# A change to a kernel

A Trainium2 kernel in raw Bass. Each change is traced through the code before it is run; then its result is given, and at the end why.

## The kernel

This version passes the check below. Parts that the changes do not touch are left out, as marked.

~~~python
import concourse.bass as bass
from concourse import mybir
from contextlib import ExitStack
import numpy as np
F32, BF16, F16, I32 = mybir.dt.float32, mybir.dt.bfloat16, mybir.dt.float16, mybir.dt.int32
ALU, ACT, AX = mybir.AluOpType, mybir.ActivationFunctionType, mybir.AxisListType
P = 128
N_NODES, N_EDGES = 3125, 53125
NT = -(-N_NODES // P)
# ... lines 10 to 17 stand in the diff
CHAINS = 8
EU = EROWS // CHAINS
# ... lines 20 to 32 stand in the diff
def table_row(t):
    return (t + (1 if t >= DUMMY // P else 0)) * P
MANY_SEMS = 100
class Mem:
    past = []
    def __init__(self, nc, name):
        self.nc, self.name, self.stack, self.sems = nc, name, ExitStack(), []
    def __enter__(self):
        self.stack.__enter__()
        return self
    def __exit__(self, *a):
        self.past.extend(self.sems)
# ... lines 45 to 49 left out
    def sb(self, name, shape, dt=F32):
        return self.stack.enter_context(self.nc.sbuf_tensor(f"{self.name}_{name}", shape, dt))
# ... lines 52 to 56 left out
def build_constants(nc, c):
    with Mem(nc, "cst") as m:
        made, seen = m.sem("made"), m.sem("seen")
        with nc.Block() as block:
            @block.gpsimd
            def _(pool):
                pool.iota(c.lane_f[:, :], pattern=[[0, 1]], base=0, channel_multiplier=1,
                          allow_small_or_imprecise_dtypes=True).then_inc(made, 1)
                pool.iota(c.iota_f[:, :], pattern=[[1, WIN]], base=0, channel_multiplier=0,
# ... lines 66 to 75 left out
                pool.affine_select(out=c.order_bias[:, :], in_=c.order_bias[:, :], compare_op=ALU.is_gt, fill=-2.0,
                                   base=0, pattern=[[1, P]], channel_multiplier=-1).then_inc(made, 1)
                pool.affine_select(out=c.before[:, :], in_=c.before[:, :], compare_op=ALU.is_gt, fill=0.0,
                                   base=0, pattern=[[1, P]], channel_multiplier=-1).then_inc(made, 1)
            @block.vector
            def _(dve):
# ... lines 82 to 91 left out
                dve.tensor_scalar(c.half_lane_f[:, :], c.lane_f[:, :], float(P // 2), -float(P // 2), ALU.is_ge, ALU.mult).then_inc(seen, 1)
                dve.tensor_scalar(c.tile_row[:, :], c.iota_f[:, 0:NT], float(DUMMY // P), None, ALU.is_ge).then_inc(seen, 1)
# ... lines 94 to 97 left out
                dve.tensor_scalar(c.tile_row[:, :], c.tile_row[:, :], float(P), None, ALU.mult).then_inc(seen, 1)
def load_edges(nc, c, src_in, dst_in, ends, part_b, stored, x_in, x_all, x_loaded, w_loads, w_loaded):
    full = EROWS - 1
    rest = N_EDGES - full * ROWE
    ready = 96
    with Mem(nc, "le") as m:
        turn = [[m.ps(f"turn{i}{k}", [P, EX, P]) for k in range(3)] for i in range(2)]
        raw = [m.sb(f"raw{i}", [EROWS, ROWE], I32) for i in range(2)]
        cut = [m.sb(f"cut{i}", [EROWS, 4, ROWE], I32) for i in range(2)]
# ... lines 107 to 111 left out
        with nc.Block() as block:
            @block.sync
            def _(sp):
# ... lines 115 to 117 left out
                for i, src in enumerate((src_in, dst_in)):
                    sp.dma_start(raw[i][ready:full, :], src[ready * ROWE:full * ROWE].rearrange("(p e) -> p e", e=ROWE)).then_inc(edges_in[i], 16)
                    sp.dma_start(raw[i][full:EROWS, 0:rest], src[full * ROWE:N_EDGES].rearrange("(p e) -> p e", p=1)).then_inc(edges_in[i], 16)
# ... lines 121 to 133 left out
            def _(dve):
# ... lines 135 to 137 left out
                for i in range(2):
                    dve.wait_ge(edges_in[i], 48)
                    dve.tensor_single_scalar(cut[i][:, 0, :], raw[i][:, :], P - 1, ALU.bitwise_and).then_inc(cut_done[i], 1)
                    dve.tensor_single_scalar(cut[i][:, 3, :], raw[i][:, :], 7, ALU.logical_shift_right).then_inc(cut_done[i], 1)
                    dve.tensor_single_scalar(cut[i][:, 1, :], raw[i][:, :], P // 2 - 1, ALU.bitwise_and).then_inc(cut_done[i], 1)
                    dve.tensor_single_scalar(cut[i][:, 2, :], raw[i][:, :], 6, ALU.logical_shift_right).then_inc(cut_done[i], 1)
                    dve.tensor_scalar(above[i][:, :], raw[i][:, :], float(DUMMY), float(P), ALU.is_ge, ALU.mult).then_inc(valued[i], 1)
                    dve.wait_ge(valued[i], 1)
                    dve.scalar_tensor_tensor(part_f[i][:, 2, :], above[i][:, :], -float(DUMMY), raw[i][:, :], ALU.add, ALU.add).then_inc(valued[i], 1)
                    dve.wait_ge(valued[i], 2)
                    dve.scalar_tensor_tensor(part_f[i][:, 2, :], raw[i][:, :], float(NPAD), part_f[i][:, 2, :],
# ... lines 149 to 181 left out
def build_neighbour_table(nc, c, g, x_in=None, x_rows=None):
    XC = EX * CHAINS
    with Mem(nc, f"ix{g.name}") as m:
# ... lines 185 to 189 left out
        cum = m.sb("cum", [P, 3, NT + 1])
        rounds_f = m.sb("rounds_f", [P, 2, NT])
        ohs = m.sem("ohs")
        def one_hots(eng, u, done):
            eng.tensor_tensor(oh_lo[:, bass.ds(u, 1), :, :].rearrange("p a t l -> p (a t) l"),
                              g.lo_c[:, bass.ds(u, 1), :, :].rearrange("p a x q -> p (a x q)").unsqueeze(2).to_broadcast([P, XC, P]),
                              c.iota_b[:, :].unsqueeze(1).to_broadcast([P, XC, P]), ALU.is_equal).then_inc(done, 1)
            eng.tensor_tensor(oh_hi[:, bass.ds(u, 1), :, :].rearrange("p a t l -> p (a t) l"),
                              g.hi_c[:, bass.ds(u, 1), :, :].rearrange("p a x q -> p (a x q)").unsqueeze(2).to_broadcast([P, XC, NT]),
                              c.iota_b[:, 0:NT].unsqueeze(1).to_broadcast([P, XC, NT]), ALU.is_equal).then_inc(done, 1)
        with Mem(nc, f"ixa{g.name}") as a:
# ... lines 201 to 203 left out
            counts = a.sb("counts", [P, XC, NT])
            deg, cls = a.sb("deg", [P, NT]), a.sb("cls", [P, NT])
            oh_cls = a.sb("oh_cls", [P, NT, P], BF16)
            equal = a.sb("equal", [P, NT, NT])
            within = a.sb("within", [P, NT])
            upto = a.sb("upto", [P, P + 1])
            sel = a.sb("sel", [P, NT, P])
            rank = a.sb("rank", [P, NT])
            rank_i = a.sb("rank_i", [P, 3, NT], I32)
            rank_f = a.sb("rank_f", [P, 2, NT])
            oh_lane = a.sb("oh_lane", [P, NT, P], BF16)
            oh_tile = a.sb("oh_tile", [P, NT, NT])
# ... lines 216 to 222 stand in the diff
                                   "based", "halved", "lanes_set"))
            with nc.Block() as block:
                @block.vector
                def _(dve):
                    n = [0]
                    def step(ins):
                        n[0] += 1
                        ins.then_inc(chain, 1)
                        dve.wait_ge(chain, n[0])
                    with dve.Fori(0, EU) as u:
                        one_hots(dve, u, ohs)
                    dve.wait_ge(g.hist_done, EU)
                    dve.tensor_copy(counts[:, :, :].rearrange("p (b c) t -> p b (c t)", b=2), hist[:, :, 0:XC // 2 * NT]).then_inc(counted, 1)
                    dve.wait_ge(counted, 1)
                    step(dve.tensor_reduce(deg[:, :], counts[:, :, :].rearrange("p c t -> p t c"), AX.X, ALU.add))
                    step(dve.tensor_scalar(deg[:, 0:NT - 1], deg[:, 0:NT - 1], 1.0, None, ALU.max))
                    step(dve.tensor_scalar(deg[0:N_NODES - (NT - 1) * P, NT - 1:NT], deg[0:N_NODES - (NT - 1) * P, NT - 1:NT], 1.0, None, ALU.max))
                    step(dve.tensor_scalar(cls[:, :], deg[:, :], -1.0, -float(P - 1), ALU.mult, ALU.max))
                    step(dve.tensor_scalar(cls[:, :], cls[:, :], float(P - 1), None, ALU.add))
# ... lines 242 to 246 left out
                    step(dve.tensor_reduce(within[:, :], equal[:, :, :], AX.X, ALU.add))
# ... lines 248 to 252 left out
                    step(dve.tensor_reduce(rank[:, :], sel[:, :, :], AX.X, ALU.add))
                    step(dve.tensor_tensor(rank[:, :], rank[:, :], within[:, :], ALU.add))
                    step(dve.tensor_copy(rank_i[:, 0, :], rank[:, :]))
                    step(dve.tensor_single_scalar(rank_i[:, 1, :], rank_i[:, 0, :], P - 1, ALU.bitwise_and))
                    step(dve.tensor_single_scalar(rank_i[:, 2, :], rank_i[:, 0, :], 7, ALU.logical_shift_right))
# ... lines 258 to 262 left out
                    dve.tensor_reduce(sdeg[:, :], by_tile[:, :, :].rearrange("p s t -> p t s"), AX.X, ALU.max).then_inc(maxed, 1)
# ... lines 264 to 266 left out
                    dve.tensor_scalar(oh_val[:, 1, :, :], oh_tile[:, :, :], c.lane_f[:, 0:1], None, ALU.mult).then_inc(valued, 1)
                    dve.wait_ge(maxed, 2)
                    step(dve.tensor_scalar(rounds_i[:, 3, :], mdeg[:, :], 1.0, 2.0, ALU.add, ALU.max))
                    step(dve.tensor_single_scalar(rounds_i[:, 0, :], rounds_i[:, 3, :], 1, ALU.logical_shift_right))
                    step(dve.tensor_copy(within[:, :], rounds_i[:, 0, :]))
                    step(dve.memset(cum[:, :, 0:1], 0.0))
                    step(dve.tensor_tensor_scan(cum[:, 0, 1:NT + 1], c.ones[:, 0:NT], within[:, :], 0.0, ALU.mult, ALU.add))
                    step(dve.tensor_tensor(by_tile[:, :, :], oh_tile[:, :, :],
                                           cum[:, 0, 0:NT].unsqueeze(1).to_broadcast([P, NT, NT]), ALU.mult))
                    step(dve.tensor_reduce(base_of[:, :], by_tile[:, :, :], AX.X, ALU.add))
                    step(dve.tensor_scalar(base_of[:, :], base_of[:, :], 2.0, None, ALU.mult))
# ... lines 278 to 290 stand in the diff
                    dve.wait_ge(sums, 1)
                    step(dve.tensor_copy(g.order[:, :], order_ps[:, :]))
                    dve.wait_ge(halved, 1)
                    step(dve.tensor_tensor(start[:, :, :], start[:, :, :], fixed[:, :, 0, :], ALU.subtract))
                @block.gpsimd
                def _(pool):
                    pool.memset(start[:, 0, :], 0.0).then_inc(started, 1)
                    pool.wait_ge(counted, 1)
                    for k in range(1, XC):
                        pool.wait_ge(started, k)
                        pool.tensor_tensor(start[:, k, :], start[:, k - 1, :], counts[:, k - 1, :], ALU.add).then_inc(started, 1)
# ... lines 302 to 337 left out
        with Mem(nc, f"ixb{g.name}") as b:
# ... lines 339 to 344 left out
            snap = b.sb("snap", [P, EX, CHAINS, NT], F16)
            earlier = b.sb("earlier", [P, 2, CHAINS, P], F16)
            pick = b.sb("pick", [P, 2, CHAINS, 2, NT])
            pos, reached, reach_sum = b.sb("pos", [P, 2]), b.sb("reached", [P, 2, NT]), b.sb("reach_sum", [P, 2])
            entry = b.sb("entry", [P, 2, 2], I32)
            lo_in, key_in = b.sem("lo_in"), b.sem("key_in")
            listing, list_ready, list_out = b.sem("listing"), b.sem("list_ready"), b.sem("list_out")
# ... lines 352 to 359 left out
            def row_loop(eng, row):
                row(0, 0, 0, True)
                with eng.Fori(0, EU // 2) as i:
                    for k in (1, 2):
                        row(i * 2 + k, k % 2, i, False)
            with nc.Block() as block:
                @block.sync
                def _(sp):
                    digits = lambda h, r, n: kp[h, :, bass.ds(r, 1), :].rearrange("q a e -> (q a) e").unsqueeze(0).to_broadcast([n, CHAINS, ROWE])
                    def load_low(r):
                        sp.dma_start(parts_bc[:, 0, :, :], digits(0, r, P)).then_inc(lo_in, 16)
                    def load_key(r):
                        for h in range(2):
                            sp.dma_start(parts_bc[h * P // 2:(h + 1) * P // 2, 1, :, :], digits(1 + h, r, P // 2)).then_inc(key_in, 16)
                    load_low(0)
                    load_key(0)
                    wins = sp.value_load(g.counts[0:1, 2:3], min_val=1, max_val=MAX_WIN)
                    with sp.Fori(0, wins) as w:
# ... lines 378 to 389 stand in the diff
                        load_low((r + 1) % EU)
                        sp.wait_ge(ohT_ready, r * 2 + 2)
                        sp.sem_inc(g.passed, 1)
                        load_key((r + 1) % EU)
                    sp.wait_ge(list_out, wins * 16 + 32)
                    sp.sem_inc(g.passed, 1)
                @block.scalar
                def _(act):
                    act.wait_ge(run_set, 2)
                    act.sem_inc(earlier_ready, 2)
                    with act.Fori(0, EU) as u:
                        for x in range(EX):
                            s = u * EX + (x + 1)
                            k = x % 2
                            act.activation(snap[:, x, :, :], of_x(run, x).rearrange("p (q t) -> p q t", t=NT), ACT.Copy).then_inc(snapped, 1)
# ... lines 405 to 407 left out
                def _(dve):
                    def list_entries(n, k, tile_cum, col_cum, cols):
                        dve.wait_ge(listing, n)
                        dve.tensor_scalar(reached[:, 0, :], tile_cum, pos[:, k:k + 1], None, ALU.is_le).then_inc(listing, 1)
                        dve.tensor_scalar(reached[:, 1, :], col_cum, pos[:, k:k + 1], None, ALU.is_le).then_inc(listing, 1)
                        dve.wait_ge(listing, n + 2)
                        dve.tensor_tensor(reached[:, 1, :], reached[:, 1, :], cols, ALU.mult).then_inc(listing, 1)
                        dve.wait_ge(listing, n + 3)
                        dve.tensor_reduce(reach_sum[:, :], reached[:, :, :], AX.X, ALU.add).then_inc(listing, 1)
                        dve.wait_ge(listing, n + 4)
                    def write_entries(k):
                        dve.tensor_scalar(entry[:, k, 0:1], reach_sum[:, 0:1], float(NT - 1), None, ALU.min).then_inc(list_ready, 1)
                        dve.tensor_tensor(entry[:, k, 1:2], reach_sum[:, 1:2], pos[:, k:k + 1], ALU.add).then_inc(list_ready, 1)
                    wins = dve.value_load(g.counts[0:1, 2:3], min_val=1, max_val=MAX_WIN)
                    dve.sem_inc(list_out, 16)
                    dve.tensor_scalar(pos[:, 0:1], c.lane_f[:, :], float(ROUNDS), None, ALU.mult).then_inc(listing, 1)
                    dve.tensor_scalar(pos[:, 1:2], c.lane_f[:, :], float(TAIL_ROUNDS), None, ALU.mult).then_inc(listing, 1)
                    with dve.Fori(0, wins) as w:
                        list_entries(w * 5 + 2, 0, cum[:, 1, 1:NT + 1], cum[:, 1, 1:NT + 1], rounds_f[:, 1, :])
# ... lines 427 to 433 stand in the diff
                    def low_one_hots(rk, r):
                        dve.wait_ge(lo_in, r * 16 + 16)
                        dve.tensor_scalar(ohT_lo[:, rk, :, :], parts_bc[:, 0, :, :], c.lane_f[:, 0:1], None, ALU.is_equal).then_inc(ohT_ready, 1)
                    def key_one_hots(rk, r):
                        dve.wait_ge(key_in, r * 32 + 32)
                        dve.tensor_scalar(ohT_key[:, rk, :, :], parts_bc[:, 1, :, :], c.half_lane_f[:, 0:1], None, ALU.is_equal).then_inc(ohT_ready, 1)
                    def pick_places(u, x, n):
                        k = x % 2
                        dve.wait_ge(found_ready, n)
                        oh = oh_hi[:, bass.ds(u, 1), x * CHAINS:(x + 1) * CHAINS, :].rearrange("p a t l -> p (a t) l")
                        dve.tensor_tensor(pick[:, k, :, :, :], found[:, k, 0:2 * XW].rearrange("p (q r t) -> p q r t", r=2, t=NT),
                                          oh.unsqueeze(2).to_broadcast([P, CHAINS, 2, NT]), ALU.mult).then_inc(picked, 1)
                    def sum_places(u, x, n):
                        k = x % 2
                        dve.wait_ge(picked, n)
                        dve.tensor_reduce(place[:, bass.ds(u, 1), x, :, :].rearrange("p a q r -> p (a q) r"),
                                          pick[:, k, :, :, :].rearrange("p q r t -> p (q r) t"), AX.X, ALU.add).then_inc(reduced, 1)
# ... lines 451 to 468 left out
                def _(pe):
# ... lines 470 to 476 left out
                    def find(uk, x, n):
# ... lines 478 to 481 left out
                        for q in range(CHAINS):
# ... lines 483 to 485 left out
                            pe.matmul(out[:, 0:NT], tl, snap[:, x, q, :], start=False, stop=False, skip_group_check=True)
# ... lines 487 to 493 left out
                    def row(u, uk, i, first):
                        for x in range(EX):
# ... lines 496 to 501 left out
                            elif not first:
# ... lines 503 to 510 left out
        with Mem(nc, f"ixc{g.name}") as d:
            window = d.ps("window", [P, WIN])
# ... lines 513 to 516 left out
            oh_c = [d.sb(f"oh_c{k}", [P, WIN], F16) for k in range(RING)]
            table_i = d.sb("table_i", [P, WIN], I32)
            if x_in is not None:
                x_ordered, row_f, row_i = d.sb("x_ordered", [P, 2 * GROUP, D]), d.sb("row_f", [P, 2, NT]), d.sb("row_i", [P, NT], I32)
# ... lines 521 to 525 left out
            with nc.Block() as block:
                @block.vector
                def _(dve):
                    dve.sem_inc(seq, 2)
                    if x_in is not None:
                        dve.tensor_copy(row_f[:, 0, :], g.order[:, :]).then_inc(row_known, 1)
                        dve.wait_ge(row_known, 1)
                        dve.tensor_scalar(row_f[:, 1, :], row_f[:, 0, :], float(DUMMY + P), -float(P), ALU.is_ge, ALU.mult).then_inc(row_known, 1)
# ... lines 534 to 537 left out
                    wins = dve.value_load(g.counts[0:1, 2:3], min_val=1, max_val=MAX_WIN)
                    with dve.Fori(0, wins) as w:
# ... lines 540 to 549 left out
                        dve.tensor_scalar(table_i[:, :], window[:, :], float(DUMMY), None, ALU.add).then_inc(g.window_ready, 1)
                        dve.tensor_scalar(place[:, :, :, :, 0], place[:, :, :, :, 0], -float(WIN), None, ALU.add).then_inc(seq, 1)
# ... lines 552 to 570 left out
                def _(act):
                    wins = act.value_load(g.counts[0:1, 2:3], min_val=1, max_val=MAX_WIN)
# ... lines 573 to 580 left out
                def _(pe):
                    pe.sem_inc(summed, RING)
                    wins = pe.value_load(g.counts[0:1, 2:3], min_val=1, max_val=MAX_WIN)
# ... lines 584 to 594 left out
                def _(sp):
                    sp.sem_inc(stored, 16)
                    wins = sp.value_load(g.counts[0:1, 2:3], min_val=1, max_val=MAX_WIN)
                    with sp.Fori(0, wins) as w:
                        sp.wait_ge(g.window_ready, w + 2)
                        sp.sem_inc(g.passed, 1)
                        sp.dma_start(g.neighbours[:, bass.ds(w * WIN, WIN)], table_i[:, :]).then_inc(stored, 16)
# ... lines 602 to 607 left out
def each_tile(eng, body, peel=1):
    with eng.Fori(0, (NT - peel) // 2) as i:
# ... lines 610 to 633 left out
def normalise(dve, out, x, mean, inv, t):
    if isinstance(t, int):
        return dve.tensor_scalar(out, x[:, t, :], mean[:, t, 0:1], inv[:, t:t + 1], ALU.subtract, ALU.mult)
    return dve.tensor_scalar(out, x[:, bass.ds(t, 1), :].rearrange("p a f -> p (a f)"),
                             mean[:, bass.ds(t, 1), 0:1].rearrange("p a f -> p (a f)"), inv[:, bass.ds(t, 1)],
                             ALU.subtract, ALU.mult)
# ... lines 640 to 650 left out
def project(nc, c, name, weights, bias, n_out, banks, a=None, norm=None, take_dve=None, store=None, n_stores=0, load=None,
            scatter=None):
    with Mem(nc, name) as m:
# ... lines 654 to 662 left out
        def stage(eng, t, s):
            eng.wait_ge(turned, t + 1)
            if norm is not None:
                normalise(eng, rows[:, s, :], *norm, t).then_inc(staged, 1)
                return
            if load is not None:
                eng.wait_ge(tiles_in, t + 1)
            eng.activation(rows[:, s, :], a[:, bass.ds(t, 1), :].rearrange("p a f -> p (a f)"), ACT.Copy).then_inc(staged, 1)
# ... lines 671 to 734 left out
                dve.sem_inc(taken, 2)
                def tile(t, s):
                    if norm is not None and not (isinstance(t, int) and t + 2 >= NT):
                        stage(dve, t + 2, s)
                    dve.wait_ge(multiplied, t + 3)
                    take_dve(dve, t, prod[:, s, :, :]).then_inc(taken, 1)
                if norm is not None:
                    for t in range(2):
                        stage(dve, t, t)
                each_tile(dve, tile, peel=3)
def attend(nc, c, g, name, heads, own, own_table, table, width, out_table, qk, bias_row=None, begin=None):
# ... lines 746 to 752 stand in the diff
    with Mem(nc, name) as m:
        rows = m.sb("rows", [P, SLOTS, ROUNDS, width])
        acc = m.sb("acc", [P, NT, h, av])
        peak = m.sb("peak", [P, NT, h])
        new_peak = m.sb("new_peak", [P, SLOTS, 1, h])
        idx = m.sb("idx", [P, SLOTS, ROUNDS], I32)
        listed = m.sb("listed", [1, LISTS * SLOTS, 2], I32)
        score = m.sb("score", [P, SLOTS, ROUNDS + 1, h])
        wv = m.sb("wv", [P, SLOTS, ROUNDS + 1, h, av])
        recip = m.sb("recip", [P, 2, NT, h])
        part = m.ps("part", [P, SLOTS, 512])
        prod = m.sb("prod", [P, ROUNDS, D + h]) if qk else m.sb("prod", [P, ROUNDS, h])
        bias_bc = None if qk else m.sb("bias_bc", [P, D])
        idx_in = [m.sem(f"idx_in{k}") for k in range(SLOTS)]
        gathered = [m.sem(f"gathered{k}") for k in range(SLOTS)]
        (own_in, own_rest, chunk_ready, multiplied, summed, maxed, shifted, exped, weighted, act_weighted, peaked, kept, part_sum,
         rescaled, added, state_set, normed, scattered, passed, biased, gelued, bias_in, list_in, list_seen, den) = (
            m.sem(s) for s in ("own_in", "own_rest", "chunk_ready", "multiplied", "summed", "maxed", "shifted",
                               "exped", "weighted", "act_weighted", "peaked", "kept", "part_sum", "rescaled", "added", "state_set",
# ... lines 772 to 780 stand in the diff
            def _(sp):
                def load_idx(col, k):
                    sp.dma_start(idx[:, k, :], g.neighbours[:, bass.ds(col, ROUNDS)]).then_inc(idx_in[k], 16)
                def col_of(at):
                    return sp.value_load(listed[0:1, bass.ds(at, 1), 1], min_val=0, max_val=MAX_COLS - ROUNDS)
                def load_list(i):
                    sp.dma_start(listed[:, bass.ds(i % LISTS * SLOTS, SLOTS), :], g.tile_of[bass.ds(i * SLOTS, SLOTS), :].unsqueeze(0)).then_inc(list_in, 16)
                def next_block(i, passed):
                    at = sp.snap(i % LISTS * SLOTS)
                    sp.wait_ge(list_in, i * 16 + 16)
                    sp.sem_inc(list_seen, 1)
                    for k in range(SLOTS):
                        sp.wait_ge(gathered[k], passed)
                        sp.sem_inc(chunk_ready, 1)
                        load_idx(col_of(at + k), k)
                    load_list(i + 1)
                sure = min(SLOTS, (N_EDGES // N_NODES + 1) // ROUNDS)
# ... lines 798 to 801 left out
                if not qk:
                    sp.dma_start(bias_bc[:, :], bias_row.rearrange("(a n) -> a n", a=1).to_broadcast([P, D])).then_inc(bias_in, 16)
                full, blocks = blocks_of(sp)
                if sure < SLOTS:
                    sp.wait_ge(list_in, 32)
                for k in range(sure, SLOTS):
                    load_idx(col_of(k), k)
                if begin is not None:
                    loads, late, cleared_first, weights_in = begin
                    for dst, src in loads:
                        sp.dma_start(dst, src).then_inc(weights_in, 16)
                    sp.wait_ge(vectors_cleared, len(cleared_first))
                    for dst, src in late:
                        sp.dma_start(dst, src).then_inc(weights_in, 16)
# ... lines 816 to 824 stand in the diff
            @block.gpsimd
            def _(pool):
                def gather_own(ts, sem):
                    for t in ts:
                        pool.indirect_dma_start(out=own[:, t, :], out_offset=None, in_=own_table,
                                                in_offset=bass.IndirectOffsetOnAxis(ap=g.order[:, t:t + 1], axis=0)).then_inc(sem, 16)
                def gather_block(i, rounds):
                    for k in range(SLOTS):
                        pool.wait_ge(idx_in[k], i * 16 + 16)
                        pool.wait_ge(weighted, i * SLOTS + (k + 1))
                        if act_rounds:
                            pool.wait_ge(act_weighted, i * SLOTS + (k + 1))
                        pool.sem_inc(passed, 1)
                        for r in range(rounds):
                            pool.indirect_dma_start(out=rows[:, k, r * ROUNDS // rounds, :], out_offset=None, in_=table,
                                                    in_offset=bass.IndirectOffsetOnAxis(ap=idx[:, k, r:r + 1], axis=0)).then_inc(gathered[k], 16)
# ... lines 841 to 845 left out
                full, blocks = blocks_of(pool)
                with pool.Fori(1, full) as i:
                    gather_block(i, ROUNDS)
                with pool.Fori(full, blocks) as i:
                    gather_block(i, TAIL_ROUNDS)
                for t in range(NT if out_table is not None else 0):
                    if t % GROUP == 0:
                        pool.wait_ge(normed if qk else gelued, t // GROUP + 1)
# ... lines 854 to 858 left out
            def _(dve):
# ... lines 860 to 862 left out
                if qk:
# ... lines 864 to 880 left out
                full, blocks = blocks_of(dve)
                def tile_at(at):
                    return dve.value_load(listed[0:1, bass.ds(at, 1), 0], min_val=0, max_val=NT - 1)
                def begin_scores(k, n, t, rounds):
                    at = slice(0, ROUNDS, ROUNDS // rounds)
# ... lines 886 to 889 left out
                    if qk:
                        q = own[:, bass.ds(t, 1), :].to_broadcast([P, rounds, D + h])
                        dve.tensor_tensor(of_row, row[:, :, 0:D + h], q, ALU.mult).then_inc(multiplied, 1)
                    else:
                        dve.tensor_tensor(of_row, row[:, :, D:D + h], own[:, bass.ds(t, 1), D + h:D + 2 * h].to_broadcast([P, rounds, h]),
                                          ALU.add).then_inc(multiplied, 1)
                def sum_scores(k, n, rounds):
                    at = slice(0, ROUNDS, ROUNDS // rounds)
                    s, of_row = score[:, k, at, :], prod[:, at, :]
                    dve.wait_ge(multiplied, n)
                    if qk:
                        dve.tensor_reduce(s, of_row.rearrange("p r (h d) -> p r h d", d=av), AX.X, ALU.add).then_inc(summed, 1)
                    else:
                        dve.scalar_tensor_tensor(s, of_row, 0.2, of_row, ALU.mult, ALU.max).then_inc(summed, 1)
                def raise_peak(k, n, rounds):
                    s = score[:, k, 0:ROUNDS + 1:ROUNDS // rounds, :]
                    dve.wait_ge(peaked, n)
                    dve.wait_ge(summed, n)
                    dve.tensor_reduce(new_peak[:, k, 0, :], s.rearrange("p r h -> p h r"), AX.X, ALU.max).then_inc(maxed, 1)
                def shift_scores(k, n, t, rounds):
                    s = score[:, k, 0:ROUNDS + 1:ROUNDS // rounds, :]
                    dve.wait_ge(maxed, n)
                    dve.tensor_tensor(s, s, new_peak[:, k, :, :].to_broadcast([P, rounds + 1, h]), ALU.subtract).then_inc(shifted, 1)
                    dve.tensor_copy(peak[:, bass.ds(t, 1), :], new_peak[:, k, :, :]).then_inc(kept, 1)
                def weight_chunk(k, n, rounds):
                    at = slice(0, dve_rounds, ROUNDS // rounds)
                    row, w = rows[:, k, at, v0:v0 + D], wv[:, k, at, :, :]
                    dve.wait_ge(exped, n)
# ... lines 918 to 928 left out
                def block_of(i, first, rounds):
                    n = [k + 1 if first else dve.snap(i * SLOTS + (k + 1)) for k in range(SLOTS)]
                    at = 0 if first else dve.snap(i % LISTS * SLOTS)
                    dve.wait_ge(list_in, 32 if first else i * 16 + 16)
                    t = [tile_at(at)]
                    for k in range(SLOTS):
                        one, two = (k - 1) % SLOTS, (k - 2) % SLOTS
                        begin_scores(k, n[k], t[k], rounds)
                        if not (first and k < 1):
                            weight_chunk(one, n[k] - 1, rounds if k else ROUNDS)
                        if k < SLOTS - 1:
                            t.append(tile_at(at + (k + 1)))
                        sum_scores(k, n[k], rounds)
# ... lines 942 to 944 left out
                        raise_peak(k, n[k], rounds)
                        if not (first and k < 2):
                            accumulate(two, n[k], t_two)
                        shift_scores(k, n[k], t[k], rounds)
# ... lines 949 to 951 left out
                with dve.Fori(1, full) as i:
                    block_of(i, False, ROUNDS)
                with dve.Fori(full, blocks) as i:
                    block_of(i, False, TAIL_ROUNDS)
                last = dve.snap(blocks * SLOTS)
                weight_chunk(SLOTS - 1, last, TAIL_ROUNDS)
                for back in (1, 0):
                    t_back = tile_at((blocks + (LISTS - 1)) % LISTS * SLOTS + (SLOTS - 1 - back))
# ... lines 960 to 966 left out
                if not qk:
                    dve.wait_ge(bias_in, 16)
                for k in range(groups):
                    part_t = slice(GROUP * k, GROUP * (k + 1))
                    dve.tensor_tensor(own[:, part_t, 0:D].rearrange("p t (h d) -> p t h d", d=dh), acc[:, part_t, :, 0:dh],
                                      recip[:, 1, part_t, :].unsqueeze(3).to_broadcast([P, GROUP, h, dh]), ALU.mult).then_inc(normed, 1)
                    if not qk:
                        dve.wait_ge(normed, k + 1)
                        dve.tensor_tensor(own[:, part_t, 0:D], own[:, part_t, 0:D], bias_bc[:, :].unsqueeze(1).to_broadcast([P, GROUP, D]),
                                          ALU.add).then_inc(biased, 1)
            @block.scalar
            def _(act):
                act.sem_inc(act_weighted, SLOTS)
                def weigh_block(i, rounds):
                    step = ROUNDS // rounds
                    for k in range(SLOTS):
# ... lines 983 to 991 stand in the diff
                            last.then_inc(act_weighted, 1)
                full, blocks = blocks_of(act)
                with act.Fori(0, full) as i:
                    weigh_block(i, ROUNDS)
                with act.Fori(full, blocks) as i:
                    weigh_block(i, TAIL_ROUNDS)
                if not qk:
                    for k in range(groups):
                        act.wait_ge(biased, k + 1)
                        out = own[:, GROUP * k:GROUP * (k + 1), 0:D]
                        act.activation(out, out, ACT.Gelu).then_inc(gelued, 1)
            @block.tensor
            def _(pe):
                pe.sem_inc(part_sum, 2)
                def sum_block(i, rounds):
                    for k in range(SLOTS):
                        pe.wait_ge(weighted, i * SLOTS + (k + 1 + SLOTS))
                        if act_rounds:
                            pe.wait_ge(act_weighted, i * SLOTS + (k + 1 + SLOTS))
                        for r in range(0, ROUNDS, ROUNDS // rounds):
                            last = pe.matmul(part[:, k, 0:h * av], c.ident[:, :], wv[:, k, r, :, :].rearrange("p h f -> p (h f)"),
                                             start=(r == 0), stop=(r == ROUNDS - ROUNDS // rounds))
                        last.then_inc(part_sum, 1)
                full, blocks = blocks_of(pe)
                with pe.Fori(0, full) as i:
                    sum_block(i, ROUNDS)
                with pe.Fori(full, blocks) as i:
                    sum_block(i, TAIL_ROUNDS)
# ... lines 1020 to 1025 left out
NE, HID = 8, 1024
# ... lines 1027 to 1046 left out
def route(nc, c, r, logits):
    with Mem(nc, "rt") as m:
# ... lines 1049 to 1053 left out
        counts_ps, before_ps = m.ps("counts", [P, 512]), m.ps("before", [P, 512])
        cum = m.sb("cum", [P, NE, NT + 1])
        last_of = m.sb("last_of", [P, NE + 1])
        n_i, n_f = m.sb("n_i", [P, NE], I32), m.sb("n_f", [P, NE])
# ... lines 1058 to 1060 left out
        sl_i = m.sb("sl_i", [P, 2, 2, NT], I32)
# ... lines 1062 to 1067 left out
        with nc.Block() as block:
# ... lines 1069 to 1077 left out
            def _(dve):
                n = [0]
                def step(ins):
                    n[0] += 1
                    ins.then_inc(chain, 1)
                    dve.wait_ge(chain, n[0])
                dve.wait_ge(ready, 1)
                dve.tensor_tensor(diff[:, :], top[:, :, 1], top[:, :, 0], ALU.subtract).then_inc(ready, 1)
# ... lines 1086 to 1095 left out
                step(dve.memset(cum[:, :, 0:1], 0.0))
                for e in range(NE):
                    step(dve.tensor_tensor_scan(cum[:, e, 1:NT + 1], c.ones[:, 0:NT],
                                                counts_ps[:, 0:NT * NE].rearrange("p (t e) -> p e t", e=NE)[:, e, :], 0.0, ALU.mult, ALU.add))
                step(dve.tensor_scalar(n_f[:, :], cum[:, :, NT], float(P - 1), float(P), ALU.add, ALU.max))
                step(dve.tensor_copy(n_i[:, :], n_f[:, :]))
                step(dve.tensor_single_scalar(n_i[:, :], n_i[:, :], 7, ALU.logical_shift_right))
# ... lines 1103 to 1106 left out
                step(dve.tensor_scalar(n_f[:, :], last_of[:, 0:NE], float(P), None, ALU.mult))
                step(dve.tensor_tensor(slot_all[:, :, :], cum[:, :, 0:NT].rearrange("p e t -> p t e"),
# ... lines 1109 to 1111 left out
                for k in range(2):
                    step(dve.tensor_tensor(pick[:, k, :, :], chosen[:, k, :, :], slot_all[:, :, :], ALU.mult))
                    step(dve.tensor_reduce(slot_f[:, k, :], pick[:, k, :, :], AX.X, ALU.add))
                step(dve.tensor_copy(r.slot[:, :, :], slot_f[:, :, :]))
                step(dve.tensor_single_scalar(sl_i[:, :, 0, :], r.slot[:, :, :], P - 1, ALU.bitwise_and))
                step(dve.tensor_single_scalar(sl_i[:, :, 1, :], r.slot[:, :, :], 7, ALU.logical_shift_right))
# ... lines 1118 to 1120 left out
                step(dve.tensor_reduce(exp_f[:, :], past[:, :, :], AX.X, ALU.add))
                step(dve.tensor_scalar(exp_f[:, :], exp_f[:, :], float(NE - 1), None, ALU.min))
# ... lines 1123 to 1143 left out
def experts(nc, c, r, xn_rows, y_rows, w):
    with Mem(nc, "ex") as m:
# ... lines 1146 to 1148 left out
        node_at = m.sb("node_at", [P, 1], I32)
# ... lines 1150 to 1158 left out
        def first_tile(eng, e, least=0):
            return eng.value_load(r.first_tile[0:1, bass.ds(e, 1)], min_val=least, max_val=MAX_SLOT_TILES)
        with nc.Block(no_gpsimd_drain=True) as block:
# ... lines 1162 to 1205 left out
            def _(dve):
                total = first_tile(dve, NE)
                dve.wait_ge(bias_in, 64)
                def scale(n):
                    e = dve.value_load(r.expert[0:1, bass.ds(n, 1)], min_val=0, max_val=NE - 1)
# ... lines 1211 to 1217 left out
                with dve.Fori(0, total) as n:
                    scale(n + 1)
                    e = dve.value_load(r.expert[0:1, bass.ds(n, 1)], min_val=0, max_val=NE - 1)
# ... lines 1221 to 1255 left out
            def _(act):
                total = first_tile(act, NE)
                act.wait_ge(bias_in, 64)
                with act.Fori(0, total) as n:
                    e = act.value_load(r.expert[0:1, bass.ds(n, 1)], min_val=0, max_val=NE - 1)
# ... lines 1261 to 1382 left out
def finish(nc, c, x, own, gw, gb, w, out, out_row):
# ... lines 1384 to 1386 left out
    with Mem(nc, "f") as m:
# ... lines 1388 to 1413 left out
        (loads, built, summed, counted, averaged, rooted, inverted, normed, turned, copied, gated, taken, chain, shifted, exped, parted, shared, weights,
         w_turned, w_copied, up1, act1, up2, weighed, act2, scaled, down, added, written) = (
            m.sem(s) for s in ("loads", "built", "summed", "counted", "averaged", "rooted", "inverted", "normed", "turned", "copied", "gated", "taken",
                               "chain", "shifted", "exped", "parted", "shared", "weights",
                               "w_turned", "w_copied", "up1", "act1", "up2", "weighed", "act2", "scaled", "down", "added", "written"))
        with nc.Block(no_gpsimd_drain=True) as block:
# ... lines 1420 to 1531 left out
            def _(act):
# ... lines 1533 to 1539 left out
                def gate_exp(k):
                    act.wait_ge(shifted, k + 1)
                    act.activation(gates[:, :, 0:E2], raw[:, :, :], ACT.Exp).then_inc(exped, 1)
# ... lines 1543 to 1577 left out
            def _(dve):
                n = [0]
                def step(ins):
                    n[0] += 1
                    ins.then_inc(chain, 1)
                    dve.wait_ge(chain, n[0])
# ... lines 1584 to 1602 left out
                def shift_gates(k):
# ... lines 1604 to 1607 left out
                    step(dve.tensor_reduce(peak[:, :], raw[:, :, :], AX.X, ALU.max))
                    dve.tensor_tensor(raw[:, :, :], raw[:, :, :], peak[:, :].unsqueeze(2).to_broadcast([P, GROUP, E2]), ALU.subtract).then_inc(shifted, 1)
                def part_gates(k):
                    dve.wait_ge(exped, k + 1)
                    step(dve.tensor_reduce(total[:, :], gates[:, :, 0:E2], AX.X, ALU.add))
# ... lines 1613 to 1620 left out
                    dve.tensor_tensor(wt[:, 0, :], top8[:, :, 1], top8[:, :, 0], ALU.subtract).then_inc(parted, 1)
# ... lines 1622 to 1679 left out
def program(nc, a, out):
    Mem.past.clear()
    dram = lambda name, shape, dt=F32: nc.dram_tensor(name, shape, dt, kind="Internal").ap()
    with Mem(nc, "all") as m:
        c = Names()
        c.lane_f, c.iota_f = m.sb("lane_f", [P, 1]), m.sb("iota_f", [P, WIN])
        c.ident, c.before, c.ones = (m.sb(x, [P, P]) for x in ("ident", "before", "ones"))
        c.order_bias, c.ones_b, c.ident_b, c.iota_b, c.before_b, c.zeros = (
            m.sb(x, [P, P], BF16) for x in ("order_bias", "ones_b", "ident_b", "iota_b", "before_b", "zeros"))
        c.ones_h = m.sb("ones_h", [P, P], F16)
        c.iota_h = m.sb("iota_h", [P, WIN], F16)
        c.minus1, c.eps = m.sb("minus1", [P, 1]), m.sb("eps", [P, 1])
        graphs = []
        for name in ("s", "d"):
            g = Names()
# ... lines 1695 to 1701 stand in the diff
            graphs.append(g)
        q_rows, kv_rows, att_rows = dram("q_rows", (TABLE_ROWS, QW)), dram("kv_rows", (TABLE_ROWS, KVW)), dram("attended_rows", (TABLE_ROWS, D))
        h_rows = [dram(f"h_rows{i}", (TABLE_ROWS, GW)) for i in range(2)]
        y_rows = dram("y_rows", (MAX_SLOT_TILES + 1, P, D))
        x_rows = dram("x_rows", (P, NT, D))
        by_half = lambda v: v.rearrange("(k p) n -> p k n", p=P)
        one_row = lambda v: v.rearrange("(o n) -> o n", o=1)
        with Mem(nc, "edges") as e:
            c.half_lane_f, c.tile_row, c.earlier_tile = e.sb("half_lane_f", [P, 1]), e.sb("tile_row", [P, NT]), e.sb("earlier_tile", [P, NT, NT])
            for g in graphs:
                g.lo_c, g.hi_c = (e.sb(f"{x}_{g.name}", [P, EU, EX, CHAINS], BF16) for x in ("lo_c", "hi_c"))
# ... lines 1713 to 1729 left out
        x, out_row = m.sb("x", [P, NT, D]), m.sb("out_row", [P, NT], I32)
# ... lines 1731 to 1735 left out
        with Mem(nc, "first") as first:
# ... lines 1737 to 1751 left out
            xn_rows = dram("xn_rows", (NPAD, D))
            add_and_norm(nc, c, att_rows, graphs[1].order, row_f, out_row, wo, bo, wr, br, weights_in, 16 * (len(loads) + len(late)), x, logits, xn_rows)
        r = Names()
        r.weight, r.slot = m.sb("r_weight", [P, 2, NT]), m.sb("r_slot", [P, 2, NT], I32)
        r.node, r.expert, r.first_tile = m.sb("r_node", [P, SLOT_COLS], I32), m.sb("r_expert", [P, SLOT_COLS], I32), m.sb("r_first_tile", [P, NE + 1], I32)
# ... lines 1757 to 1771 left out
def project_qkv(nc, c, wt, bias, w_ready, x, x_loaded, key_stored, q_rows, kv_rows, fills):
# ... lines 1773 to 1775 left out
    q_scale = float(hd ** -0.5)
    with Mem(nc, "qk") as m:
# ... lines 1778 to 1792 left out
        def by_head(cols):
            return cols.rearrange("p (h d) -> p h d", d=hd)
# ... lines 1795 to 1904 left out
def add_and_norm(nc, c, att_rows, order, row_f, out_row, wo, bo, wr, br, weights_in, all_weights, x, logits, xn_rows):
# ... lines 1906 to 1909 left out
    with Mem(nc, "an") as m:
# ... lines 1911 to 1922 left out
        with nc.Block(no_gpsimd_drain=True) as block:
# ... lines 1924 to 2000 left out
            def _(dve):
# ... lines 2002 to 2005 left out
                dve.tensor_scalar(row_f[:, 1, :], row_f[:, 0, :], float(DUMMY + P), -float(P), ALU.is_ge, ALU.mult).then_inc(row_known, 1)
# ... lines 2007 to 2023 left out
                def norm_group(i, out, rows, k):
# ... lines 2025 to 2027 left out
                    for t in range(GROUP * k, GROUP * (k + 1)):
                        dve.tensor_scalar(out[:, t, :], rows[:, t, :], mean[:, i, t, 0:1], inv[:, i, t:t + 1], ALU.subtract, ALU.mult).then_inc(normed[i], 1)
# ... lines 2030 to 2063 left out
def kernel(**inputs):
# ... lines 2065 to 2068 left out
    for name, full in ARRAYS.items():
        v = np.ascontiguousarray(inputs[full])
# ... lines 2071 to 2080 left out
~~~

## The check

Each version is built for the chip and then run in the instruction-level simulator with its race detector on. The run must end, and the outputs must be finite and agree with the reference within bounds. A version can fail by a data race, a semaphore race, a deadlock, NaN or inf, wrong values, a read of memory that it has not written, or a refusal by the build. The simulator fills memory that was never written with NaN and refuses most reads of bytes that still belong to an earlier tile. The race detector takes semaphore waits and drains, with what follows from them, as order. Queue order serves between TensorE's matmuls and transposes, except in the row-tile case below; on another engine it does not order a compute instruction's write after an earlier compute instruction's read, whatever the distance. It also counts as data races, when nothing orders them, two engines on one PSUM bank and 32-partition quadrant, reads included; two matmuls from different row tiles of one tiling mode into one bank and quadrant; and two Pool instructions in which different Q7 cores both read or both write the same 16 partitions, the cores being counted from each operand's start partition. A wait on an engine's compute instruction covers its earlier compute instructions. Most reads of SBUF or PSUM bytes last written under another tensor's name are refused, padding included.

## Change 1, to the kernel above

~~~diff
--- before.py
+++ after.py
@@ -10,8 +10,9 @@
 NPAD = NT * P
 DUMMY = 15 * P
 TABLE_ROWS = NPAD + P
-ROUNDS = 4
-TAIL_ROUNDS = ROUNDS // 2
+ROUNDS = 6
+TAIL_ROUNDS = 2
+PAIRS = ROUNDS // TAIL_ROUNDS
 ROWE = 512
 EROWS = -(-N_EDGES // ROWE)
 EX = ROWE // P
@@ -20,13 +21,13 @@
 ETILES = EROWS * EX
 WIN = 512
 SLOTS = 4
-TAIL = 48
+TAIL = 64
 LISTS = 4
 SPARE = ROUNDS * (SLOTS - 1)
 MAX_WIN = -(-(N_EDGES + 3 * NT + ROUNDS * (TAIL + 2 * SLOTS)) // WIN)
 MAX_COLS = MAX_WIN * WIN
 MAX_CHUNKS = MAX_COLS // ROUNDS
-MIN_FULL = (N_EDGES // P - 3 * NT) // ROUNDS
+MIN_FULL = (N_EDGES // P // 2 - (PAIRS - 1) * NT) // PAIRS
 MAX_FULL = MAX_CHUNKS - TAIL - SLOTS
 KEY_PAD = 4095
 RMAX = bass.bass_isa.ReduceOp.max
@@ -216,7 +217,7 @@
             oh_val = a.sb("oh_val", [P, 2, NT, NT], BF16)
             by_tile = a.sb("by_tile", [P, NT, NT])
             sdeg, mdeg = a.sb("sdeg", [P, NT]), a.sb("mdeg", [P, NT])
-            rounds_i = a.sb("rounds_i", [P, 4, NT], I32)
+            rounds_i, n_full = a.sb("rounds_i", [P, 4, NT], I32), a.sb("n_full", [P, 1])
             base_of = a.sb("base_of", [P, NT])
             chain, counted, classed, class_sums, laned, valued, sums, maxed, started, based, halved, lanes_set = (
                 a.sem(x) for x in ("chain", "counted", "classed", "class_sums", "laned", "valued", "sums", "maxed", "started",
@@ -278,13 +279,17 @@
                     dve.wait_ge(started, XC)
                     dve.tensor_tensor(start[:, :, :], start[:, :, :],
                                       base_of[:, :].unsqueeze(1).to_broadcast([P, XC, NT]), ALU.add).then_inc(based, 1)
-                    step(dve.tensor_single_scalar(rounds_i[:, 1, :], rounds_i[:, 0, :], 1, ALU.logical_shift_right))
-                    step(dve.tensor_single_scalar(rounds_i[:, 2, :], rounds_i[:, 0, :], 1, ALU.bitwise_and))
-                    step(dve.tensor_scalar(rounds_f[:, 0, :], rounds_i[:, 1, :], float(ROUNDS), None, ALU.mult))
-                    step(dve.tensor_scalar(rounds_f[:, 1, :], rounds_i[:, 2, :], float(TAIL_ROUNDS), None, ALU.mult))
+                    step(dve.tensor_scalar(rounds_i[:, 1, :], within[:, :], 1.0 / PAIRS, None, ALU.mult))
+                    step(dve.tensor_copy(rounds_f[:, 0, :], rounds_i[:, 1, :]))
+                    step(dve.scalar_tensor_tensor(rounds_f[:, 1, :], rounds_f[:, 0, :], float(PAIRS), within[:, :], ALU.mult, ALU.is_gt))
+                    step(dve.tensor_tensor(rounds_f[:, 0, :], rounds_f[:, 0, :], rounds_f[:, 1, :], ALU.subtract))
+                    step(dve.tensor_reduce(n_full[:, :], rounds_f[:, 0, :], AX.X, ALU.add))
+                    step(dve.tensor_copy(g.counts[:, 0:1], n_full[:, :]))
+                    step(dve.scalar_tensor_tensor(rounds_f[:, 1, :], rounds_f[:, 0, :], -float(PAIRS), within[:, :], ALU.mult, ALU.add))
+                    step(dve.tensor_scalar(rounds_f[:, 0, :], rounds_f[:, 0, :], float(ROUNDS), None, ALU.mult))
+                    step(dve.tensor_scalar(rounds_f[:, 1, :], rounds_f[:, 1, :], float(TAIL_ROUNDS), None, ALU.mult))
                     for k in (1, 2):
                         step(dve.tensor_tensor_scan(cum[:, k, 1:NT + 1], c.ones[:, 0:NT], rounds_f[:, k - 1, :], 0.0, ALU.mult, ALU.add))
-                    step(dve.tensor_copy(g.counts[:, 0:1], cum[:, 1, NT:NT + 1]))
                     step(dve.tensor_scalar(g.counts[:, 1:2], cum[:, 2, NT:NT + 1], float(TAIL_ROUNDS), None, ALU.max))
                     step(dve.tensor_scalar(g.counts[:, 2:3], cum[:, 0, NT:NT + 1], 2.0, float(SPARE + WIN - 1), ALU.mult, ALU.add))
                     step(dve.tensor_single_scalar(g.counts[:, 2:3], g.counts[:, 2:3], 9, ALU.logical_shift_right))
@@ -378,12 +383,12 @@
                         sp.wait_ge(list_ready, w * 2 + 2)
                         sp.sem_inc(g.passed, 1)
                         sp.dma_start(g.tile_of[bass.ds(w * P, P), :], entry[:, 0, :]).then_inc(list_out, 16)
-                    cols = sp.value_load(g.counts[0:1, 0:1], min_val=ROUNDS * MIN_FULL, max_val=ROUNDS * MAX_FULL)
+                    full = sp.value_load(g.counts[0:1, 0:1], min_val=MIN_FULL, max_val=MAX_FULL)
                     sp.wait_ge(list_ready, wins * 2 + 2)
                     sp.sem_inc(g.passed, 1)
                     sp.wait_ge(list_out, wins * 16 + 16)
                     sp.sem_inc(g.passed, 1)
-                    sp.dma_start(g.tile_of[bass.ds((cols + (ROUNDS * SLOTS - 1)) // (ROUNDS * SLOTS) * SLOTS, TAIL), :],
+                    sp.dma_start(g.tile_of[bass.ds((full + (SLOTS - 1)) // SLOTS * SLOTS, TAIL), :],
                                  entry[0:TAIL, 1, :]).then_inc(list_out, 16)
                     with sp.Fori(0, EU) as r:
                         sp.wait_ge(ohT_ready, r * 2 + 1)
@@ -427,7 +432,7 @@
                         dve.wait_ge(list_out, w * 16 + 16)
                         write_entries(0)
                         dve.wait_ge(list_ready, w * 2 + 2)
-                        dve.tensor_scalar(pos[:, 0:1], pos[:, 0:1], float(WIN), None, ALU.add).then_inc(listing, 1)
+                        dve.tensor_scalar(pos[:, 0:1], pos[:, 0:1], float(ROUNDS * P), None, ALU.add).then_inc(listing, 1)
                     list_entries(wins * 5 + 2, 1, cum[:, 2, 1:NT + 1], cum[:, 2, 0:NT], rounds_f[:, 0, :])
                     write_entries(1)
                     dve.sem_inc(picked, 2)
@@ -746,7 +751,7 @@
     h, dh = heads, D // heads
     av = dh + 1
     v0 = D + h if qk else 0
-    act_rounds = ROUNDS // 2 if qk else 0
+    act_rounds = ROUNDS // 3 if qk else 0
     dve_rounds = ROUNDS - act_rounds
     early = GROUP if qk else NT
     groups = NT // GROUP
@@ -772,9 +777,9 @@
                                "normed", "scattered", "passed", "biased", "gelued", "bias_in", "list_in", "list_seen", "den"))
         vectors_cleared = m.sem("vectors_cleared") if begin is not None else None
         def blocks_of(eng):
-            cols = eng.value_load(g.counts[0:1, 0:1], min_val=ROUNDS * MIN_FULL, max_val=ROUNDS * MAX_FULL)
-            tail_cols = eng.value_load(g.counts[0:1, 1:2], min_val=TAIL_ROUNDS, max_val=TAIL_ROUNDS * NT)
-            full = eng.snap((cols + (ROUNDS * SLOTS - 1)) // (ROUNDS * SLOTS))
+            full = eng.value_load(g.counts[0:1, 0:1], min_val=MIN_FULL, max_val=MAX_FULL)
+            tail_cols = eng.value_load(g.counts[0:1, 1:2], min_val=TAIL_ROUNDS, max_val=TAIL_ROUNDS * (PAIRS - 1) * NT)
+            full = eng.snap((full + (SLOTS - 1)) // SLOTS)
             return full, eng.snap(full + (tail_cols + (TAIL_ROUNDS * SLOTS - 1)) // (TAIL_ROUNDS * SLOTS))
         with nc.Block(no_gpsimd_drain=True) as block:
             @block.sync
@@ -816,9 +821,9 @@
                 with sp.Fori(1, full) as i:
                     next_block(i, i * (16 * ROUNDS))
                 with sp.Fori(full, blocks) as i:
-                    next_block(i, (i + full) * (16 * TAIL_ROUNDS))
+                    next_block(i, (i + full * (PAIRS - 1)) * (16 * TAIL_ROUNDS))
                 for k in range(SLOTS):
-                    sp.wait_ge(gathered[k], (blocks + full) * (16 * TAIL_ROUNDS))
+                    sp.wait_ge(gathered[k], (blocks + full * (PAIRS - 1)) * (16 * TAIL_ROUNDS))
                     sp.sem_inc(chunk_ready, 1)
                 sp.wait_ge(list_in, blocks * 16 + 16)
                 sp.sem_inc(list_seen, 1)
@@ -983,9 +988,12 @@
                         n = act.snap(i * SLOTS + (k + 1))
                         act.wait_ge(shifted, n)
                         act.activation(wv[:, k, 0:ROUNDS + 1:step, :, dh], score[:, k, 0:ROUNDS + 1:step, :], ACT.Exp).then_inc(exped, 1)
-                        if act_rounds:
+                        if act_rounds and rounds < ROUNDS:
                             act.wait_ge(exped, n)
-                            for r in range(dve_rounds, ROUNDS, step):
+                            act.sem_inc(act_weighted, 1)
+                        elif act_rounds:
+                            act.wait_ge(exped, n)
+                            for r in range(dve_rounds, ROUNDS):
                                 for e in range(h):
                                     last = act.activation(wv[:, k, r, e, 0:dh], rows[:, k, r, v0 + e * dh:v0 + (e + 1) * dh], ACT.Copy,
                                                           scale=wv[:, k, r, e, dh:dh + 1])
@@ -1695,7 +1703,7 @@
             g.name = name
             g.order, g.counts = m.sb(f"order_{name}", [P, NT], I32), m.sb(f"counts_{name}", [P, 3], I32)
             g.key_parts = dram(f"key_parts_{name}", (3, EROWS * ROWE), BF16)
-            g.tile_of = dram(f"tile_of_{name}", (MAX_CHUNKS, 2), I32)
+            g.tile_of = dram(f"tile_of_{name}", (MAX_WIN * P, 2), I32)
             g.neighbours = dram(f"neighbours_{name}", (P, MAX_COLS), I32)
             g.hist_done, g.window_ready, g.passed = (
                 m.sem(f"{x}_{name}") for x in ("hist_done", "window_ready", "passed"))
~~~

### Trace

1. The hunks in order.
- Constants: ROUNDS 4→6, TAIL_ROUNDS stays 2, PAIRS=3, TAIL 48→64, and MIN_FULL is rederived.
- `n_full` is added as a [P,1] F32 tile.
- DVE chain: splits pairs into full chunks and tail pairs. `counts[0]` becomes a number of chunks instead of columns.
- SP tail-list write: its offset is computed from chunks.
- `pos` step: WIN → ROUNDS*P.
- `act_rounds`: ROUNDS//3.
- `blocks_of`: new loads and bounds.
- SP `gathered` counts use PAIRS-1.
- ACT tail branch: becomes `sem_inc(act_weighted, 1)`.
- `tile_of` holds MAX_WIN*P rows.
- Implicit effects: `rows`, `idx`, `score`, `wv` and `prod` grow, SPARE becomes 18, and `sure` changes.

2. Constants. NT=25, EROWS=104, EU=13. MAX_WIN = ceil((53125+75+6*72)/512) = ceil(53632/512) = 105. MAX_COLS=53760, MAX_CHUNKS=8960, MAX_FULL=8892. MIN_FULL=(207-50)//3=52. Is 52 a true lower bound for the loaded value? The pairs over all tiles are at least 53125/128/2, about 207. Each tile loses at most 2 pairs to the tail, so full ≥ 157/3, and the bound holds.

3. The split. `within` was filled by `tensor_copy(within, rounds_i[:, 0, :])`, and no printed line rewrites it before its new reads. It holds pairs p. `rounds_i[1]` is p/3 converted to int. If conversion goes to nearest, p=8 gives 3. Then 3*3 > 8 is 1, and the subtract gives 2. With truncation, p=9 needs 9*(1/3) not to fall below 3; fp32 1/3 lies slightly above the real value, so it stays at 3. The remainder is therefore 0..2 either way. Then `rounds_f[0]`=6*q and `rounds_f[1]`=2*rem. Each instruction is a `step`, so each waits for the one before. The reduce writes fp32 `n_full` and the copy converts it to I32, so no accumulation lands in an integer. The operands are all SBUF tiles starting at partition 0, which DVE may use.

4. The scan order. cum[1] and cum[2] scan the scaled rows, after the two multiplies. `counts[0]` uses `n_full`, taken before the multiply by 6, so it counts chunks. `counts[1]`=max(cum2,2) ≤ 2*2*25=100, which matches the new maximum.

5. The lists. Full entry j has pos=6j. Its tile is the count of cum1 ends ≤ pos, and its column is pos plus the tail columns of those tiles. Lane 127 of window 0 is at 762, and window 1 starts at 768 because of `float(ROUNDS * P)`. The numbering is continuous. A tail entry has pos=2j, with `cum[:, 2, 0:NT]` as starts. For tile t with two tail chunks, both see cum2[t] ≤ pos, so both add tile t's own 6q columns, and the second lands 2 columns further. A tile with no tail has its start equal to the next one's start, and it is included or excluded correctly.

6. Do padding entries stay inside? Full padding is at most 3 chunks past the total, columns total..total+18, and SPARE=18. Tail padding starts at most at total+4 when some tail exists, or total+6 when none does. Loading six index columns ends at total+12. `wins` covers total+18, so those columns were written.

7. `tile_of` bounds. A window writes rows w*128..+128 with w ≤ 104, and 13440 rows exist. The tail write ends at most at 8892+64. There are at most 13 tail blocks plus the prefetched one, 56 rows, and TAIL=64 covers them. The overlap of the tail write with window writes is closed by `sp.wait_ge(list_out, wins * 16 + 16)`.

8. `sure` = min(4, 18//6) = 3, where it was 4. The branch `if sure < SLOTS` now runs: `sp.wait_ge(list_in, 32)`, then `load_idx(col_of(3), 3)`. Is chunk k<3 surely at column 6k of tile 0? The largest degree is at least 17, so there are at least 9 pairs and at least 3 full chunks; yes. Are both lists issued before that wait? Lines 798 to 801 are left out. DVE's first wait and SP's `next_block(1)` also need 32. No printed line shows the issues themselves. `listed` list 0 is overwritten only by load_list(4), at i=3, after SP has waited on `gathered[3]`, which follows the index load that came from this read. That closes the reuse.

9. SP waits on `gathered`. Full block i: i*96. Tail i: full*96+(i-full)*32 = (i+2*full)*32, as written. The end value (blocks+2*full)*32 agrees with Pool's increments of 6 and 2 per slot.

10. Slices in a tail block, step 3. Pool gathers into rows 0 and 3, with idx 0 and 1. Scores use 0 and 3, and peak and exp use 0:7:3 = 0,3,6. DVE weights slice(0,4,3) = 0,3 for qk and slice(0,6,3) = 0,3 otherwise. PE runs r=0,3 with stop at r==3. All agree, so ACT has nothing to weight in a qk tail. Lines 918 to 928, where the multiply is issued, are left out; whether a broadcast count there suits 4 of 6 rounds cannot be read.

11. `weight_chunk(one, n[k] - 1, rounds if k else ROUNDS)` at k=0 of a second tail block weights rounds 0..3 (or 0..5) of slot 3 although only 0 and 3 are fresh. Do the stale ones matter? `rows` 1,2 and `wv` 1,2 were written by full blocks, so they are neither NaN nor unwritten. PE reads only 0 and 3. ACT writes `wv` dh only at 0,3,6, and DVE has waited on `exped`. Harmless.

12. ACT tail: `act.wait_ge(exped, n)` and then `act.sem_inc(act_weighted, 1)`. Could the sequencer increment overtake the last full block's `last.then_inc`? The Trainium skill's page on PSUM warns that a sequencer instruction does not wait for engine completion. Here the explicit wait on this chunk's exp, which follows those activations on the strict FIFO, orders it. The counts stay one per chunk, starting from 4. Pool's i*4+k+1 and PE's i*4+k+5 are still met. Rows 4 and 5 are not rewritten in tails, and full-block readers of reused rows 0 and 3 are covered by `weighted`.

13. WAR on `wv` in a new block. ACT's exp waits on `shifted` n, and DVE reaches that only after `accumulate(two...)`, whose `part_sum` wait is in left-out lines. The ordering is independent of ROUNDS. PSUM `part` keeps four banks.

14. Space. `rows` grows by half and `wv` from 5 to 7 rounds, some tens of KiB in total if D is 256. D and KVW are not printed, so the total cannot be formed. This is a residual risk of a refusal.

15. Weighing. No printed line yields a fault: counts, slices, list arithmetic and bounds all agree. The riskiest new access is SP's read of `listed` entry 3 before the loop, closed by `sp.wait_ge(list_in, 32)`. Next is the bare ACT increment, closed by the wait on `exped`. The remaining doubts are SBUF space and the unseen multiply. A pass is forecast.

Verdict before the run: it passes the check (chance of passing: 77 in 100).

### Result

The version passed the check. It also gave the right result on a Trainium2 chip.

## Why change 1 passed

A near version failed with a semaphore race:

~~~text
SemaphoreRace: Activation (I-9642) increments semaphore 131:att_act_weighted from 72 to 73 and is not ordered after Pool (I-8583)'s wait for it >= 72, which can be met by Activation (I-9620) (incremented it to 72) and also by this update: on hardware the wait may pass after either.
~~~

From that version to this one:

~~~diff
--- before.py
+++ after.py
@@ -990,4 +990,5 @@
                         act.activation(wv[:, k, 0:ROUNDS + 1:step, :, dh], score[:, k, 0:ROUNDS + 1:step, :], ACT.Exp).then_inc(exped, 1)
                         if act_rounds and rounds < ROUNDS:
+                            act.wait_ge(exped, n)
                             act.sem_inc(act_weighted, 1)
                         elif act_rounds:
~~~

The weakest place is the tail branch of `weigh_block`. There ACT no longer copies anything and raises `act_weighted` with `act.sem_inc(act_weighted, 1)`. The PSUM skill page gives the rule: a sequencer instruction waits only for earlier ones to be dispatched, not completed. The bare increment could therefore overtake the `last.then_inc(act_weighted, 1)` of a full chunk still in flight.

`act.wait_ge(exped, n)` prevents this. The exp of chunk n stands behind those copies on ACT's strict FIFO, so its completion covers them.

The near version lacks only that line. Its message says Pool's wait for 72 can be met by I-9620 (to 72) or by I-9642 (72 to 73). With the start value 4, 72 means 68 chunks, 17 whole blocks. So I-9620 is likely the last full chunk's copy and I-9642 the first tail chunk's bare increment; the message does not label them.

Pool's tail gathers rewrite only rounds 0 and 3. PE, however, waits on the same count before it reads rounds 4 and 5 of `wv`, so an early increment could let it sum unfinished values. That is likely on a chip, not run.

The rest agrees: the `gathered` counts (i + 2·full)·32, the slices 0, 3 and 6, and the list columns.

The trace in hindsight. Step 12 decided it: it asked whether the increment could overtake the last full block's `last.then_inc` and closed this with the `exped` wait, the very line the near version lacks. Recounted and right: MIN_FULL 52, MAX_WIN 105, `sure` 3, 56 of 64 tail rows, and the final `gathered` value. Steps 8, 10 and 13 rested in part on left-out lines (the list loads, the multiply of `weight_chunk`, the `part_sum` wait), and step 14 could not form the space total. The pass settles these doubts: the build found space, and the unseen lines suit six rounds. Step 12 named Pool's and PE's waits but did not say that PE's read of `wv` is the one at risk.

To carry over. When a branch loses its engine work but must still raise that work's semaphore, check, for each wait that does not count the bare sequencer increment, that the increment is ordered after that wait or stands behind an explicit drain, or a wait on a completion, that follows the engine increments which that wait counts.
